# A change to a kernel

A Trainium2 kernel in Tile. Each change is traced through the code before it is run; then its result is given, and at the end why.

## The kernel

This version passes the check below. Parts that the changes do not touch are left out, as marked.

~~~python
import math
from contextlib import ExitStack
import concourse.bass as bass
import concourse.tile as tile
from concourse import mybir
from concourse.masks import make_identity
from concourse._compat import with_exitstack
F32 = mybir.dt.float32
I32 = mybir.dt.int32
U32 = mybir.dt.uint32
U8 = mybir.dt.uint8
AF = mybir.ActivationFunctionType
ALU = mybir.AluOpType
AX = mybir.AxisListType
P = 128
D = 512
KT = D // P
S = 64
HD = 128
NKV = 8
GQ = 4
CH = 512
NB = CH // S
NH = NB // 4
KB = 32
KH = S // KB
TT = CH // P
INTER = 1376
FG = 256
NSLOT = 128
BOT = 64
RDIM = 48
VB = 32
EPS = 1e-5
BIG = 3.0e38
@with_exitstack
def tile_xattn_ffn_2_layers(ctx: ExitStack, tc: tile.TileContext, a: dict, out: bass.AP):
    nc = tc.nc
    x_d = a["x"]
    NTOK = x_d.shape[0]
    NCH = NTOK // CH
    NT = NTOK // P
    const = ctx.enter_context(tc.tile_pool(name="const", bufs=1))
    xp = ctx.enter_context(tc.tile_pool(name="xp", bufs=1))
    wp = ctx.enter_context(tc.tile_pool(name="wp", bufs=2))
    ap_ = ctx.enter_context(tc.tile_pool(name="ap", bufs=2))
    sm = ctx.enter_context(tc.tile_pool(name="sm", bufs=2))
    psp = ctx.enter_context(tc.tile_pool(name="psp", bufs=6, space=bass.MemoryType.PSUM))
    def mm_tile(name):
        return psp.tile([P, CH], F32, tag="mm", name=name)
    def st_tile(name):
        return psp.tile([P, 2, CH], F32, tag="st", name=name, bufs=1)
    def m2_tile(name):
        return ap_.tile([P, CH], F32, tag="m2", name=name, bufs=4)
    def a8_tile(name):
        return ap_.tile([P, GQ, CH], F32, tag="a8", name=name, bufs=3)
    def w8_tile(name):
        return wp.tile([P, 4, CH], F32, tag="w8", name=name, bufs=3)
    def wkv_tile(name):
        return wp.tile([P, 2 * CH], F32, tag="wkv", name=name, bufs=2)
    def tmp_tile(name):
        return ap_.tile([P, 2, CH], F32, tag="tmp", name=name)
    def sp_tile(name):
        return ap_.tile([P, 2, CH], F32, tag="sp", name=name, bufs=2)
    x_sb, xnT, ctxT = [], [], []
    for c in range(NCH):
        x_sb.append(xp.tile([P, TT, D], F32, tag=f"x{c}", name=f"x{c}"))
        xnT.append(xp.tile([P, KT, CH], F32, tag=f"xnT{c}", name=f"xnT{c}"))
        ctxT.append(xp.tile([P, KT, CH], F32, tag=f"ctxT{c}", name=f"ctxT{c}"))
    def load_x(c, q):
        for t in range(TT):
            q.dma_start(x_sb[c][:, t, :], x_d[(c * TT + t) * P : (c * TT + t + 1) * P, :])
    def load_ctx(c, q):
        q.dma_start(
            ctxT[c], a["ctxT"][:, c * CH : (c + 1) * CH].rearrange("(k p) t -> p k t", p=P)
        )
    load_x(0, nc.scalar)
    cosT = const.tile([P, KH, 4, KB], F32, tag="cosT", name="cosT")
    sinT = const.tile([P, KH, 4, KB], F32, tag="sinT", name="sinT")
    ident = const.tile([P, P], F32, tag="ident", name="ident")
    make_identity(nc, ident)
    nhalf = const.tile([P, 16], F32, tag="nhalf", name="nhalf")
    nc.gpsimd.memset(nhalf, -0.5)
    neg = const.tile([P, 2], F32, tag="neg", name="neg")
    nc.gpsimd.memset(neg[:, 0:1], -1.0e9 * math.sqrt(HD))
    nc.gpsimd.memset(neg[:, 1:2], -BIG)
    sh = const.tile([P, 1], I32, tag="sh", name="sh")
    nc.gpsimd.iota(sh, pattern=[[0, 1]], base=0, channel_multiplier=1)
    nc.vector.tensor_scalar(sh, sh, 7, 2, ALU.bitwise_and, ALU.logical_shift_left)
    minv = const.tile([P, NCH, NH * KH, S], U8, tag="minv", name="minv")
    mraw = {}
    def load_mask(c):
        w = NH * KH * S
        mraw[c] = m2_tile(f"mraw{c}")
        nc.scalar.dma_start(mraw[c][:, 0:w], a["mask1"][:, c * w : (c + 1) * w])
    def mask_flags(c):
        w = NH * KH * S
        nc.vector.tensor_scalar(
            minv[:, c].rearrange("p f q -> p (f q)"), mraw[c][:, 0:w], 0.0, None, ALU.is_equal
        )
    mask0 = const.tile([P, KH, S], F32, tag="mask0", name="mask0")
    fold = const.tile([P, KB], F32, tag="fold", name="fold")
    nc.gpsimd.memset(fold, 0.0)
    for j in range(4):
        nc.vector.tensor_copy(fold[j * KB : (j + 1) * KB, :], ident[j * KB : (j + 1) * KB, j * KB : (j + 1) * KB])
    wqk = const.tile([P, 2], F32, tag="wqk", name="wqk")
    def key_weight():
        nc.vector.tensor_tensor(wqk[:, 0:1], wqk[:, 0:1], wqk[:, 1:2], ALU.mult)
    def rsqrt(dst, src):
        nc.gpsimd.tensor_tensor(dst, src, nhalf[:, : src.shape[-1]], ALU.pow)
    def layernorm(c, name, each=None):
        st = sm.tile([P, TT, 6], F32, tag="st", name=f"st{name}{c}")
        mv = sm.tile([P, TT, 2], F32, tag="mv", name=f"mv{name}{c}")
        ve = sm.tile([P, TT], F32, tag="ve", name=f"ve{name}{c}")
        rs = sm.tile([P, TT], F32, tag="rs", name=f"rs{name}{c}")
        for t in range(TT):
            nc.vector.bn_stats(st[:, t, :], x_sb[c][:, t, :])
            nc.vector.bn_aggr(mv[:, t, :], st[:, t, :])
        nc.vector.tensor_scalar(ve, mv[:, :, 1], EPS, None, ALU.add)
        rsqrt(rs, ve)
        for t in range(TT):
            xn = m2_tile(f"xn{name}{c}_{t}")
            ins = nc.vector.tensor_scalar(
                xn, x_sb[c][:, t, :], mv[:, t, 0:1], rs[:, t : t + 1], ALU.subtract, ALU.mult
            )
            pt = mm_tile(f"xt{name}{c}_{t}")
            for k in range(KT):
                nc.tensor.transpose(
                    pt[:, k * P : (k + 1) * P], xn[:, k * P : (k + 1) * P], ident
                )
            nc.scalar.copy(
                xnT[c][:, :, t * P : (t + 1) * P], pt.rearrange("p (k t) -> p k t", k=KT)
            )
            if each is not None:
                each(c, t, xn)
        return ins.ins
    def by_seq(t):
        return t.rearrange("p j t -> p (j t)").rearrange("p (b h q) -> p b h q", b=NB, h=GQ)
    def spread(name, cols):
        out = m2_tile(name)
        nc.vector.transpose(
            out.rearrange("p (g q) -> p g q", q=KB), cols.unsqueeze(2).to_broadcast([P, 16, KB])
        )
        return out
    def key_blocks(kT):
        return kT.rearrange("p (f e j k) -> p f e j k", f=NH, j=4, e=KH)
    class Attention:
        def __init__(self, layer):
            self.L = layer
            self.wq, self.wkv, self.wo = {}, {}, {}
            self.names = (
                ("L0_wq", "L0_wk", "L0_wv", "L0_wo")
                if layer == 0
                else ("L1_wqT", "L1_wkT", "L1_wvT", "L1_woT")
            )
        def load_in(self, g):
            self.load_kv(g)
            self.load_q(g)
        def load_q(self, g):
            w = w8_tile(f"wq{self.L}_{g}")
            nc.sync.dma_start(
                w,
                a[self.names[0]][:, g * GQ * HD : (g + 1) * GQ * HD].rearrange(
                    "(k p) n -> p k n", p=P
                ),
            )
            self.wq[g] = w
        def load_kv(self, g):
            kv = wkv_tile(f"wkv{self.L}_{g}").rearrange("p (k j n) -> p k j n", k=KT, j=2)
            for j, n in enumerate(self.names[1:3]):
                nc.sync.dma_start(
                    kv[:, :, j, :],
                    a[n][:, g * HD : (g + 1) * HD].rearrange("(k p) n -> p k n", p=P),
                )
            self.wkv[g] = kv
        def load_out(self, g):
            w = w8_tile(f"wo{self.L}_{g}")
            nc.sync.dma_start(
                w,
                a[self.names[3]][g * GQ * HD : (g + 1) * GQ * HD, :].rearrange(
                    "(h p) n -> p h n", p=P
                ),
            )
            self.wo[g] = w
        def project(self, g, c):
            return self.project0(g, c) if self.L == 0 else self.project1(g, c)
        def project0(self, g, c):
# ... lines 188 to 190 left out
            kT = ap_.tile([P, CH], F32, tag="kT", name=f"kT{n}")
            v = ap_.tile([P, TT, HD], F32, tag="v", name=f"v{n}")
            def project_v():
                ps = mm_tile(f"pv{n}")
                for t in range(TT):
                    for k in range(KT):
                        nc.tensor.matmul(
                            ps[:, t * HD : (t + 1) * HD],
                            ctxT[c][:, k, t * P : (t + 1) * P],
                            wkv[:, k, 1, :],
                            start=(k == 0),
                            stop=(k == KT - 1),
                        )
                nc.scalar.copy(v.rearrange("p t d -> p (t d)"), ps)
# ... lines 205 to 221 left out
                    def over(table, lo, hi):
                        flat = table[lo:hi].rearrange("p e j k -> p (e j k)")
                        return flat.unsqueeze(1).to_broadcast([hi - lo, NH, 4 * S])
# ... lines 225 to 228 left out
                    def over(table, lo, hi):
                        return table[lo:hi, :, 0].unsqueeze(1).to_broadcast([hi - lo, NB, KH, KB])
# ... lines 231 to 237 left out
        def project1(self, g, c):
# ... lines 239 to 241 left out
            kT = ap_.tile([P, CH], F32, tag="kT", name=f"kT{n}")
            v = ap_.tile([P, TT, HD], F32, tag="v", name=f"v{n}")
# ... lines 244 to 260 left out
            ks = sm.tile([P, TT], F32, tag="ks", name=f"ks{n}")
            nc.vector.tensor_reduce(ks, ksq, AX.X, ALU.add)
            kr = sm.tile([P, TT], F32, tag="kr", name=f"kr{n}")
# ... lines 264 to 268 left out
            part = sm.tile([P, GQ, NB * S // KB], F32, tag="part", name=f"part{n}")
# ... lines 270 to 292 left out
        def query_norms(self, g, c, part):
# ... lines 294 to 300 left out
            qs = sm.tile([P, 16], F32, tag="qs", name=f"qs{n}")
            qr = sm.tile([P, 16], F32, tag="qr", name=f"qr{n}")
# ... lines 303 to 305 left out
        def scores(self, g, c, state):
            n = f"{self.L}_{g}_{c}"
            qT, kT, _, part = state
            rb = None if part is None else self.query_norms(g, c, part)
            st = st_tile(f"S{n}")
            s5 = st.rearrange("p f (e w) -> p f e w", e=KH)
            for f in range(NH):
                for e in range(KH):
                    for j in range(4):
                        nc.tensor.matmul(
                            s5[j * KB : (j + 1) * KB, f, e],
                            kT[:, f, e, j],
                            qT[:, f * 4 + j].rearrange("p h q -> p (h q)"),
                            start=True,
                            stop=True,
                        )
            return st, rb
        def softmax(self, g, c, st, rb):
            n = f"{self.L}_{g}_{c}"
            W = GQ * S
            s5 = st.rearrange("p f (e w) -> p f e w", e=KH)
            def per_query(t):
                return t.rearrange("p (f w) -> p f w", f=NH).unsqueeze(2).to_broadcast([P, NH, KH, W])
            s = sp_tile(f"s{n}")
            sv = s.rearrange("p f (e w) -> p f e w", e=KH)
            if self.L == 0:
                sh4 = [P, NH * KH, GQ, S]
                nc.vector.copy_predicated(
                    st.rearrange("p f (e h q) -> p (f e) h q", e=KH, h=GQ),
                    minv[:, c].unsqueeze(2).to_broadcast(sh4),
                    neg[:, 0:1].unsqueeze(2).unsqueeze(3).to_broadcast(sh4),
                )
                src = s5
                scale = 1.0 / math.sqrt(HD)
            else:
                nc.vector.tensor_tensor(sv, s5, per_query(rb), ALU.mult)
                for f in range(NH):
                    sh4 = [P, KH, GQ, S]
                    sf = s[:, f].rearrange("p (e h q) -> p e h q", e=KH, h=GQ)
                    nc.gpsimd.tensor_tensor(
                        sf, sf, mask0.unsqueeze(2).to_broadcast(sh4), ALU.add
                    )
                src = sv
                scale = 1.0
            def over_keys(name, t, op):
                r = sm.tile([P, NH, KH, W // KB], F32, tag="r2", name=f"r2{name}")
                nc.vector.tensor_reduce(
                    r.rearrange("p f e g -> p (f e g)"),
                    t.rearrange("p f e (g q) -> p (f e g) q", q=KB),
                    AX.X,
                    op,
                    apply_transpose=True,
                )
                m = sm.tile([P, NH, W // KB], F32, tag="m1", name=f"m1{name}")
                nc.vector.tensor_tensor(m, r[:, :, 0], r[:, :, 1], op)
                return m.rearrange("p f g -> p (f g)")
            mx = over_keys(f"x{n}", src, ALU.max)
            nc.vector.tensor_tensor(sv, src, per_query(spread(f"mb{n}", mx)), ALU.subtract)
            sf = s.rearrange("p f w -> p (f w)")
            nc.scalar.activation(sf, sf, AF.Exp, scale=scale)
            sums = over_keys(f"s{n}", sv, ALU.add)
            nc.vector.reciprocal(sums, sums)
            ib = spread(f"ib{n}", sums)
            for f in range(NH):
                nc.gpsimd.tensor_tensor(
                    sv[:, f],
                    sv[:, f],
                    ib[:, f * W : (f + 1) * W].unsqueeze(1).to_broadcast([P, KH, W]),
                    ALU.mult,
                )
            return sv
        def values(self, g, c, state, probs):
            n = f"{self.L}_{g}_{c}"
            v = state[2].rearrange("p (f e) d -> p f e d", f=NH)
            W = GQ * S
            oT = a8_tile(f"oT{n}")
            o5 = oT.rearrange("p h (f j q) -> p j f h q", f=NH, j=4)
            po = [mm_tile(f"po{n}_{j}") for j in range(4)]
            for f in range(NH):
                for e in range(KH):
                    for j in range(4):
                        rows = slice(j * KB, (j + 1) * KB)
                        nc.tensor.matmul(
                            po[j][:, f * W : (f + 1) * W],
                            v[rows, f, e],
                            probs[rows, f, e],
                            start=(e == 0),
                            stop=(e == KH - 1),
                        )
            for j in range(4):
                nc.scalar.copy(o5[:, j], po[j].rearrange("p (f h q) -> p f h q", f=NH, h=GQ))
            return oT
        def output(self, g, c, oT):
            n = f"{self.L}_{g}_{c}"
            for t in (0, 2, 1, 3):
                ps = mm_tile(f"pout{n}_{t}")
                for h in range(GQ):
                    nc.tensor.matmul(
                        ps,
                        oT[:, h, t * P : (t + 1) * P],
                        self.wo[g][:, h, :],
                        start=(h == 0),
                        stop=(h == GQ - 1),
                    )
                nc.vector.tensor_tensor(x_sb[c][:, t, :], x_sb[c][:, t, :], ps, ALU.add)
        def start(self):
            self.state = self.project(0, 0)
        def run(self, hooks, joined, after):
            steps = [(g, c) for g in range(NKV) for c in range(NCH)]
            state = self.state
            before = None
            for i, (g, c) in enumerate(steps):
                for hook in hooks.get((g, c), ()):
                    hook()
                if c == 0 and g + 1 < NKV:
                    self.load_in(g + 1)
                if c == NCH - 1 and g + 1 < NKV:
                    self.load_out(g + 1)
                if before is not None:
                    oT = self.values(*before)
                st, rb = self.scores(g, c, state)
                if before is not None:
                    self.output(*before[:2], oT)
                probs = self.softmax(g, c, st, rb)
                done = before is not None and before[0] == NKV - 1
                if done:
                    joined(before[1])
                if i + 1 < len(steps):
                    nxt = self.project(*steps[i + 1])
                if done:
                    after(before[1])
                before, state = (g, c, state, probs), nxt
            self.output(*before[:2], self.values(*before))
            joined(before[1])
            after(before[1])
    R_GS, R_GZ, R_DS, R_DZ = 0, 32, 64, 96
    NG, NGD = a["scales_gu"].shape[0], a["scales_down"].shape[0]
    ffn = {}
    def ffn_constants():
        sz = const.tile([P, 2 * INTER], F32, tag="c11", name="sz")
        oh = const.tile([P, INTER], F32, tag="oh", name="oh")
        gi = tmp_tile("gi0")
        gi2 = tmp_tile("gi1")
        pidx = const.tile([P, 1], F32, tag="pidx", name="pidx")
        qz = m2_tile("qz").bitcast(U32)
        zi = m2_tile("zi").bitcast(U32)
        nc.scalar.dma_start(sz[R_GS : R_GS + NG, :], a["scales_gu"])
        nc.scalar.dma_start(sz[R_DS : R_DS + NGD, 0:D], a["scales_down"])
        for base, cnt, name in ((R_GZ, NG, "qzeros_gu"), (R_DZ, NGD, "qzeros_down")):
            w = a[name].shape[1]
            rows = slice(base, base + cnt)
            nc.scalar.dma_start(qz[rows, 0:w], a[name])
            zv = sz[rows, 0 : 8 * w].rearrange("p (w e) -> p w e", e=8)
            for e in range(8):
                nc.vector.tensor_scalar(
                    zi[rows, 0:w],
                    qz[rows, 0:w],
                    4 * e,
                    15,
                    ALU.logical_shift_right,
                    ALU.bitwise_and,
                )
                nc.vector.tensor_copy(zv[:, :, e], zi[rows, 0:w])
        for base, cnt, name in (
            (R_GS, NG, "g_idx_gu"),
            (R_GZ, NG, "g_idx_gu"),
            (R_DS, NGD, "g_idx_down"),
            (R_DZ, NGD, "g_idx_down"),
        ):
            rows = slice(base, base + cnt)
            total = a[name].shape[1]
            nc.gpsimd.iota(
                pidx[rows],
                pattern=[[0, 1]],
                base=0,
                channel_multiplier=1,
                allow_small_or_imprecise_dtypes=True,
            )
            for at, gt in ((0, gi), (2 * CH, gi2)):
                w = min(2 * CH, total - at)
                if w <= 0:
                    continue
                gv = gt.rearrange("p j t -> p (j t)")[rows, 0:w].bitcast(I32)
                o = oh[rows, at : at + w]
                nc.scalar.dma_start(gv, a[name][0:1, at : at + w].to_broadcast([cnt, w]))
                nc.vector.tensor_scalar(o, gv, 0.0, float(cnt), ALU.is_lt, ALU.mult)
                nc.vector.tensor_tensor(o, o, gv, ALU.add)
                nc.vector.tensor_scalar(o, o, 0.0, float(cnt - 1), ALU.max, ALU.min)
                nc.vector.tensor_scalar(o, o, pidx[rows], None, ALU.is_equal)
        ffn["sz"], ffn["oh"] = sz, oh
    groups = [(f, min(FG, INTER - f)) for f in range(0, INTER, FG)]
    wgu, wd = {}, {}
    def ffn_tiles(i):
        f0, fw = groups[i]
        return [(f, min(P, f0 + fw - f)) for f in range(f0, f0 + fw, P)]
    def ffn_load(i):
        f0, fw = groups[i]
        w = w8_tile(f"wgu{i}").rearrange("p k (j f) -> p k j f", j=2)
        for k in range(KT):
            for j in range(2):
                nc.sync.dma_start(
                    w[:, k, j, 0:fw].bitcast(U32),
                    a["qweight_gu"][16 * k : 16 * k + 16, j * INTER + f0 : j * INTER + f0 + fw]
                    .unsqueeze(1)
                    .to_broadcast([16, 8, fw]),
                )
        wgu[i] = w
        d = wkv_tile(f"wd{i}").rearrange("p (t n) -> p t n", t=2)
        for t, (f, w_) in enumerate(ffn_tiles(i)):
            nc.sync.dma_start(
                d[0:w_, t, :].bitcast(U32),
                a["qweight_down"][f // 8 : (f + w_) // 8, :]
                .unsqueeze(1)
                .to_broadcast([w_ // 8, 8, D]),
            )
        wd[i] = d
    def dequant(w, sc_ps, z_ps):
        wi = w.bitcast(U32)
        nc.vector.scalar_tensor_tensor(w, wi, 1.0, z_ps, ALU.subtract, ALU.subtract)
        nc.vector.tensor_tensor(w, w, sc_ps, ALU.mult)
    def nibbles(w, rows):
        wi = w.bitcast(U32)
        nc.vector.tensor_scalar(
            wi, wi, sh[0:rows, :].bitcast(U32), 15, ALU.logical_shift_right, ALU.bitwise_and
        )
    def ffn_dequant(i):
        f0, fw = groups[i]
        sz, oh = ffn["sz"], ffn["oh"]
        w, d = wgu[i], wd[i]
        for k in range(KT):
            nibbles(w[:, k, :, 0:fw], P)
            pp = [mm_tile(f"pgz{i}_{k}_{side}") for side in range(2)]
            for side, base in enumerate((R_GS, R_GZ)):
                rows = slice(base, base + NG)
                nc.tensor.matmul(
                    pp[side][:, 0 : 2 * fw],
                    oh[rows, k * P : (k + 1) * P],
                    sz[rows, :].rearrange("p (j f) -> p j f", j=2)[:, :, f0 : f0 + fw],
                    start=True,
                    stop=True,
                )
            pv = [x[:, 0 : 2 * fw].rearrange("p (j f) -> p j f", j=2) for x in pp]
            dequant(w[:, k, :, 0:fw], pv[0], pv[1])
        for t, (f, w_) in enumerate(ffn_tiles(i)):
            nibbles(d[0:w_, t, :], w_)
            pp = [mm_tile(f"pdz{i}_{t}_{side}") for side in range(2)]
            for side, base in enumerate((R_DS, R_DZ)):
                rows = slice(base, base + NGD)
                nc.tensor.matmul(
                    pp[side][0:w_, :], oh[rows, f : f + w_], sz[rows, 0:D], start=True, stop=True
                )
            dequant(d[0:w_, t, :], pp[0][0:w_, :], pp[1][0:w_, :])
    def ffn_up(i, c):
        hT = a8_tile(f"hT{i}_{c}")
        w = wgu[i]
        for t, (f, w_) in enumerate(ffn_tiles(i)):
            ps = []
            for j in range(2):
                p = mm_tile(f"pgu{i}_{c}_{t}_{j}")
                for k in range(KT):
                    nc.tensor.matmul(
                        p[0:w_, :],
                        w[:, k, j, t * P : t * P + w_],
                        xnT[c][:, k, :],
                        start=(k == 0),
                        stop=(k == KT - 1),
                    )
                ps.append(p)
            nc.scalar.activation(hT[0:w_, t, :], ps[0][0:w_, :], AF.Silu)
            nc.vector.tensor_tensor(hT[0:w_, t, :], hT[0:w_, t, :], ps[1][0:w_, :], ALU.mult)
        return hT
    def ffn_down(i, c, hT):
        tiles = ffn_tiles(i)
        for tk in range(TT):
            p = mm_tile(f"pd{i}_{c}_{tk}")
            for t, (f, w_) in enumerate(tiles):
                nc.tensor.matmul(
                    p,
                    hT[0:w_, t, tk * P : (tk + 1) * P],
                    wd[i][0:w_, t, :],
                    start=(t == 0),
                    stop=(t == len(tiles) - 1),
                )
            nc.vector.tensor_tensor(x_sb[c][:, tk, :], x_sb[c][:, tk, :], p, ALU.add)
    def ffn_run(hooks, joined, last):
        steps = [(i, c) for i in range(len(groups)) for c in range(NCH)]
        pending = None
        def down():
            ffn_down(*pending)
            if pending[0] == len(groups) - 1:
                joined(pending[1])
        for i, c in steps:
            hT = ffn_up(i, c)
            if pending is not None:
                down()
            pending = (i, c, hT)
            if c == 0 and i + 1 < len(groups):
                ffn_load(i + 1)
            if c == 1 and i + 1 < len(groups):
                ffn_dequant(i + 1)
            for hook in hooks.get((i, c), ()):
                hook()
        last()
        down()
    mem = {}
    def mem_constants():
        fc = const.tile([P, 2 * INTER], F32, tag="c11", name="fc")
        tp = a8_tile("memtmp").rearrange("p a b -> p (a b)")
        at = [0, 0]
        def carve(which, rows, width):
            src = (fc, tp)[which]
            s = src[0:rows, at[which] : at[which] + width]
            at[which] += width
            return s
        q = nc.scalar
        mem["wq"] = carve(0, P, KT * BOT).rearrange("p (k n) -> p k n", k=KT)
        mem["wu1"] = carve(0, P, KT * P).rearrange("p (k n) -> p k n", k=KT)
        mem["v3"] = carve(0, P, D)
        mem["m2"] = carve(0, BOT, 2 * NSLOT)
        mem["lr"] = carve(0, P, NSLOT)
        for n in ("wu2", "bu1", "gw", "gb", "bu2"):
            mem[n] = carve(0, P, 1)
        keys = carve(1, BOT, NSLOT)
        wr = carve(1, RDIM, BOT)
        wrT = carve(1, BOT, RDIM)
        rk = carve(1, RDIM, NSLOT)
        valT = carve(1, P, KT * NSLOT).rearrange("p (k n) -> p k n", k=KT)
        wvd = carve(1, P, KT * VB).rearrange("p (k n) -> p k n", k=KT)
        wvu = carve(1, VB, D)
        v2 = carve(1, VB, NSLOT)
        q.dma_start(mem["wq"], a["WqT"].rearrange("(k p) n -> p k n", p=P))
        q.dma_start(mem["wu1"], a["Wu1T"].rearrange("(k p) n -> p k n", p=P))
        q.dma_start(mem["lr"], a["log_rel"].to_broadcast([P, NSLOT]))
        q.dma_start(mem["wu2"], a["Wu2T"])
        q.dma_start(mem["bu1"], a["bu1"])
        q.dma_start(mem["gw"], a["gate_w1"].to_broadcast([P, 1]))
        q.dma_start(mem["gb"], a["gate_bias"].to_broadcast([P, 1]))
        q.dma_start(mem["bu2"], a["bu2"].to_broadcast([P, 1]))
        q.dma_start(keys, a["keysT"])
        q.dma_start(wr, a["Wr"])
        q.dma_start(wrT, a["WrT"])
        q.dma_start(valT, a["valuesT"].rearrange("(k p) n -> p k n", p=P))
        q.dma_start(wvd, a["WvdT"].rearrange("(k p) n -> p k n", p=P))
        q.dma_start(wvu, a["WvuT"])
        p = mm_tile("prk")
        nc.tensor.matmul(p[0:RDIM, 0:NSLOT], wrT, keys, start=True, stop=True)
        nc.vector.tensor_copy(rk, p[0:RDIM, 0:NSLOT])
        p = mm_tile("pm2")
        nc.tensor.matmul(p[0:BOT, 0:NSLOT], wr, rk, start=True, stop=True)
        nc.vector.tensor_copy(mem["m2"][:, 0:NSLOT], p[0:BOT, 0:NSLOT])
        nc.vector.tensor_copy(mem["m2"][:, NSLOT : 2 * NSLOT], keys)
        p = mm_tile("pv2")
        for k in range(KT):
            nc.tensor.matmul(
                p[0:VB, 0:NSLOT], wvd[:, k, :], valT[:, k, :], start=(k == 0), stop=(k == KT - 1)
            )
        nc.vector.tensor_copy(v2, p[0:VB, 0:NSLOT])
        p = mm_tile("pv3")
        nc.tensor.matmul(p, v2, wvu, start=True, stop=True)
        nc.vector.tensor_copy(mem["v3"], p)
        mem["vst"] = const.tile([P, NT, 2], F32, tag="vst", name="vst")
        mem["lrn"] = const.tile([P, NT], F32, tag="lrn", name="lrn")
    def mem_each(c, t, xn):
        g = c * TT + t
        st = sm.tile([P, 6], F32, tag="st2", name=f"st2_{g}")
        nc.vector.bn_stats(st, xn)
        nc.vector.bn_aggr(mem["vst"][:, g, :], st)
        nc.gpsimd.tensor_tensor(x_sb[c][:, t, :], x_sb[c][:, t, :], xn, ALU.add)
    def mem_weights(c):
        py = mm_tile(f"pqy_{c}")
        for k in range(KT):
            nc.tensor.matmul(
                py[0:BOT, :], mem["wq"][:, k, :], xnT[c][:, k, :], start=(k == 0), stop=(k == KT - 1)
            )
        qy = m2_tile(f"qy{c}")
        nc.vector.tensor_copy(qy[0:BOT, :], py[0:BOT, :])
        p = mm_tile(f"pu1_{c}")
        for k in range(KT):
            nc.tensor.matmul(
                p, mem["wu1"][:, k, :], xnT[c][:, k, :], start=(k == 0), stop=(k == KT - 1)
            )
        pr = st_tile(f"pr{c}").rearrange("p j (t n) -> p (j t) n", t=2)
        for t in range(TT):
            nc.tensor.matmul(
                pr[:, t, :], qy[0:BOT, t * P : (t + 1) * P], mem["m2"], start=True, stop=True
            )
        gT = m2_tile(f"gT{c}")
        nc.scalar.activation(gT, p, AF.Gelu_apprx_tanh, bias=mem["bu1"])
        pl = mm_tile(f"pl{c}")
        for t in range(TT):
            nc.tensor.matmul(
                pl[:, t : t + 1], gT[:, t * P : (t + 1) * P], mem["wu2"], start=True, stop=True
            )
        nc.vector.tensor_copy(mem["lrn"][:, c * TT : (c + 1) * TT], pl[:, 0:TT])
        bc = [P, TT, NSLOT]
        lr = mem["lr"].unsqueeze(1).to_broadcast(bc)
        r, rr, att = (xnT[c][:, k, :].rearrange("p (t n) -> p t n", t=TT) for k in range(3))
        nc.vector.scalar_tensor_tensor(
            r, pr[:, :, 0:NSLOT], 1.0 / math.sqrt(RDIM), lr, ALU.mult, ALU.add
        )
        nc.vector.scalar_tensor_tensor(
            att, pr[:, :, NSLOT : 2 * NSLOT], 1.0 / math.sqrt(BOT), lr, ALU.mult, ALU.add
        )
        top = sm.tile([P, TT, 8], F32, tag="top", name=f"top{c}")
        for t in range(TT):
            nc.vector.max(top[:, t, :], r[:, t, :])
            nc.vector.match_replace(rr[:, t, :], top[:, t, :], r[:, t, :], -BIG)
        left = sm.tile([P, TT, NSLOT], U8, tag="left", name=f"left{c}", bufs=1)
        nc.vector.tensor_tensor(left, rr, r, ALU.is_equal)
        nc.vector.copy_predicated(
            att, left, neg[:, 1:2].unsqueeze(2).to_broadcast(bc)
        )
        mx = sm.tile([P, TT], F32, tag="mx", name=f"mmx{c}")
        sums = sm.tile([P, TT], F32, tag="sums", name=f"msum{c}")
        nc.vector.tensor_reduce(mx, att, AX.X, ALU.max)
        nc.vector.tensor_tensor(att, att, mx.unsqueeze(2).to_broadcast(bc), ALU.subtract)
        nc.scalar.activation(att, att, AF.Exp)
        nc.vector.tensor_reduce(sums, att, AX.X, ALU.add)
        nc.vector.reciprocal(sums, sums)
        nc.vector.tensor_tensor(att, att, sums.unsqueeze(2).to_broadcast(bc), ALU.mult)
        mem["att", c] = att
    def mem_values(c):
        att = mem["att", c]
        pt = mm_tile(f"pwt{c}")
        for t in range(TT):
            nc.tensor.transpose(pt[:, t * P : (t + 1) * P], att[:, t, :], ident)
        wT = m2_tile(f"wT{c}")
        nc.scalar.copy(wT, pt)
        for t in range(TT):
            p = mm_tile(f"paux{c}_{t}")
            nc.tensor.matmul(p, wT[:, t * P : (t + 1) * P], mem["v3"], start=True, stop=True)
            if c < NCH - 1:
                nc.scalar.copy(xnT[c][:, t, :], p)
            mem["aux", c, t] = p if c == NCH - 1 else xnT[c][:, t, :]
    def g_tile(n, w):
        return sm.tile([P, w], F32, tag=f"g_{n}", name=f"g_{n}", bufs=1)
    def mem_mean():
        ones = m2_tile("ones")[:, 0:P]
        nc.gpsimd.memset(ones, 1.0)
        lv, rec = g_tile("lv", NT), g_tile("rec", 1)
        nc.scalar.activation(lv, mem["vst"][:, :, 1], AF.Ln, bias=1.0)
        p = mm_tile("plv")
        nc.tensor.matmul(p[:, 0:NT], ones, lv, start=True, stop=True)
        nc.vector.tensor_reduce(rec, p[:, 0:NT], AX.X, ALU.add)
        nc.vector.tensor_scalar(rec, rec, 1.0 / NTOK, 1e-6, ALU.mult, ALU.add)
        nc.vector.reciprocal(rec, rec)
        mem["lv"], mem["rec"] = lv, rec
    def mem_gate(name, c0, c1):
        cols = slice(c0 * TT, c1 * TT)
        u, sg, gate = (g_tile(f"{n}{name}", (c1 - c0) * TT) for n in ("u", "sg", "gate"))
        nc.vector.tensor_scalar(u, mem["lv"][:, cols], mem["rec"], 0.5, ALU.mult, ALU.mult)
        nc.scalar.activation(sg, mem["lrn"][:, cols], AF.Sigmoid, bias=mem["bu2"])
        nc.vector.scalar_tensor_tensor(u, sg, 2.5, u, ALU.mult, ALU.add)
        nc.vector.tensor_scalar(u, u, 0.0, 5.0, ALU.max, ALU.min)
        nc.vector.tensor_scalar(u, u, 0.5, 1.0 / 1.5, ALU.subtract, ALU.mult)
        nc.vector.tensor_scalar(u, u, 0.0, 1.0, ALU.max, ALU.min)
        nc.vector.tensor_scalar(u, u, mem["gw"], mem["gb"], ALU.mult, ALU.add)
        nc.scalar.activation(sg, u, AF.Sigmoid)
        nc.vector.scalar_tensor_tensor(gate, sg, 0.05, sg, ALU.is_ge, ALU.mult)
        for c in range(c0, c1):
            o4 = a8_tile(f"o{c}")
            for t in range(TT):
                g = c * TT + t
                col = g - c0 * TT
                o = o4[:, t, :]
                aux, by, x = mem["aux", c, t], gate[:, col : col + 1], x_sb[c][:, t, :]
                if t % 2 == 0 or c == NCH - 1:
                    nc.vector.scalar_tensor_tensor(o, aux, by, x, ALU.mult, ALU.add)
                else:
                    nc.scalar.activation(o, aux, AF.Copy, scale=by)
                    nc.gpsimd.tensor_tensor(o, o, x, ALU.add)
                q = nc.sync if t % 2 == 0 else nc.scalar
                q.dma_start(out[g * P : (g + 1) * P, :], o)
    att0, att1 = Attention(0), Attention(1)
    last = NCH - 1
    att0.load_kv(0)
    load_ctx(0, nc.sync)
    att0.load_q(0)
    nc.scalar.dma_start(cosT, a["cosT"])
    nc.scalar.dma_start(sinT, a["sinT"])
    load_mask(0)
    att0.load_out(0)
    for c in range(1, NCH):
        load_ctx(c, nc.sync)
        load_x(c, nc.scalar)
    for j in range(4):
        nc.scalar.dma_start(mask0[j * KB : (j + 1) * KB], a["mask0"])
    nc.scalar.dma_start(wqk[:, 0:1], a["q_norm"])
    nc.scalar.dma_start(wqk[:, 1:2], a["k_norm"])
    first = layernorm(0, "a")
    att0.start()
    def behind_first(c):
        with tc.issue_after(first):
            mask_flags(c)
            if c == 0:
                key_weight()
            if c < last:
                load_mask(c + 1)
                layernorm(c + 1, "a")
    att0.run(
        {
            **{(0, c): [lambda c=c: behind_first(c)] for c in range(NCH)},
            (1, 0): [ffn_constants],
            (NKV - 1, 0): [lambda: ffn_load(0)],
            (NKV - 1, last): [lambda: ffn_dequant(0)],
        },
        lambda c: layernorm(c, "b"),
        lambda c: None,
    )
    ffn_run(
        {(len(groups) - 1, 0): [lambda: att1.load_in(0), lambda: att1.load_out(0)]},
        lambda c: layernorm(c, "c"),
        att1.start,
    )
    att1.run(
        {(1, 0): [mem_constants]},
        lambda c: (mem_values(c - 1) if c > 0 else None, layernorm(c, "d", mem_each)),
        mem_weights,
    )
    mem_mean()
    mem_gate("a", 0, last)
    mem_values(last)
    mem_gate("b", last, NCH)
def kernel(**inputs):
    import numpy as np
    import concourse.bacc as bacc
    from concourse.bass_utils import run_bass_kernel_spmd as run
    i = {k: np.asarray(v) for k, v in inputs.items()}
    B, S_, D_ = i["x"].shape
    dim = np.arange(0, HD, 2, dtype=np.float32)
    inv = (np.float32(1.0) / np.float32(10000.0) ** (dim / np.float32(HD))).astype(np.float32)
    ang = inv[:, None] * np.arange(S_, dtype=np.float32)[None, :]
    cos, sin = np.cos(ang).astype(np.float32), np.sin(ang).astype(np.float32)
    def tables(t):
        keys = np.broadcast_to(t.reshape(-1, KH, 1, KB), (HD, KH, 4, KB))
        return keys.reshape(HD, KH, 4, KB)
    arrays = {
# ... lines 843 to 860 left out
        "qzeros_gu": i["L0_ffn_qzeros_gu"],
        "scales_gu": i["L0_ffn_scales_gu"],
        "g_idx_gu": i["L0_ffn_g_idx_gu"].reshape(1, -1),
        "qweight_down": i["L0_ffn_qweight_down"],
        "qzeros_down": i["L0_ffn_qzeros_down"],
        "scales_down": i["L0_ffn_scales_down"],
        "g_idx_down": i["L0_ffn_g_idx_down"].reshape(1, -1),
        "L1_wqT": i["L1_xattn_q_proj_w"].T,
        "L1_wkT": i["L1_xattn_k_proj_w"].T,
# ... lines 870 to 890 left out
    for name, arr in arrays.items():
        arr = np.ascontiguousarray(arr)
        feeds[f"in_{name}"] = arr
        aps[name] = nc.dram_tensor(
            f"in_{name}", arr.shape, mybir.dt.from_np(arr.dtype), kind="ExternalInput"
        ).ap()
    out = nc.dram_tensor("out_0", (B * S_, D_), F32, kind="ExternalOutput").ap()
# ... lines 898 to 902 left out
~~~

## The check

Each version is built for the chip and then run in the instruction-level simulator with its race detector on. The run must end, and the outputs must be finite and agree with the reference within bounds. A version can fail by a data race, a semaphore race, a deadlock, NaN or inf, wrong values, a read of memory that it has not written, or a refusal by the build. The simulator fills memory that was never written with NaN and refuses most reads of bytes that still belong to an earlier tile. Tile gives a tile its slot at its first write; tiles of one tag take their slots in the order in which the code first writes them, while other ready work may be reordered; a deadlock over slots is found when the kernel is built.

## Change 1, to the kernel above

~~~diff
--- before.py
+++ after.py
@@ -6,6 +6,7 @@
 from concourse.masks import make_identity
 from concourse._compat import with_exitstack
 F32 = mybir.dt.float32
+BF16 = mybir.dt.bfloat16
 I32 = mybir.dt.int32
 U32 = mybir.dt.uint32
 U8 = mybir.dt.uint8
@@ -108,7 +109,8 @@
         nc.vector.tensor_tensor(wqk[:, 0:1], wqk[:, 0:1], wqk[:, 1:2], ALU.mult)
     def rsqrt(dst, src):
         nc.gpsimd.tensor_tensor(dst, src, nhalf[:, : src.shape[-1]], ALU.pow)
-    def layernorm(c, name, each=None):
+    norms = {}
+    def norm_stats(c, name):
         st = sm.tile([P, TT, 6], F32, tag="st", name=f"st{name}{c}")
         mv = sm.tile([P, TT, 2], F32, tag="mv", name=f"mv{name}{c}")
         ve = sm.tile([P, TT], F32, tag="ve", name=f"ve{name}{c}")
@@ -118,6 +120,9 @@
             nc.vector.bn_aggr(mv[:, t, :], st[:, t, :])
         nc.vector.tensor_scalar(ve, mv[:, :, 1], EPS, None, ALU.add)
         rsqrt(rs, ve)
+        norms[c] = mv, rs
+    def norm_apply(c, name, each=None):
+        mv, rs = norms[c]
         for t in range(TT):
             xn = m2_tile(f"xn{name}{c}_{t}")
             ins = nc.vector.tensor_scalar(
@@ -410,7 +415,7 @@
                 nc.vector.tensor_tensor(x_sb[c][:, t, :], x_sb[c][:, t, :], ps, ALU.add)
         def start(self):
             self.state = self.project(0, 0)
-        def run(self, hooks, joined, after):
+        def run(self, hooks, joined, after, between=lambda c: None):
             steps = [(g, c) for g in range(NKV) for c in range(NCH)]
             state = self.state
             before = None
@@ -424,6 +429,8 @@
                 if before is not None:
                     oT = self.values(*before)
                 st, rb = self.scores(g, c, state)
+                if g == NKV - 1 and c > 1:
+                    between(c - 2)
                 if before is not None:
                     self.output(*before[:2], oT)
                 probs = self.softmax(g, c, st, rb)
@@ -435,22 +442,49 @@
                 if done:
                     after(before[1])
                 before, state = (g, c, state, probs), nxt
-            self.output(*before[:2], self.values(*before))
+            oT = self.values(*before)
+            between(NCH - 2)
+            self.output(*before[:2], oT)
             joined(before[1])
-            after(before[1])
     R_GS, R_GZ, R_DS, R_DZ = 0, 32, 64, 96
     NG, NGD = a["scales_gu"].shape[0], a["scales_down"].shape[0]
     ffn = {}
     def ffn_constants():
-        sz = const.tile([P, 2 * INTER], F32, tag="c11", name="sz")
-        oh = const.tile([P, INTER], F32, tag="oh", name="oh")
-        gi = tmp_tile("gi0")
-        gi2 = tmp_tile("gi1")
-        pidx = const.tile([P, 1], F32, tag="pidx", name="pidx")
+        sz = const.tile([P, 2 * INTER], BF16, tag="sz", name="sz")
+        oh = const.tile([P, INTER], BF16, tag="oh", name="oh")
+        pidx = const.tile([P, 3], F32, tag="pidx", name="pidx")
+        for base, cnt, parts in ((R_GS, NG, 3), (R_GZ, NG, 1), (R_DS, NGD, 3), (R_DZ, NGD, 1)):
+            rows = slice(base, base + parts * cnt)
+            idx, p1, p2 = (pidx[rows, k : k + 1] for k in range(3))
+            nc.gpsimd.iota(
+                idx,
+                pattern=[[0, 1]],
+                base=0,
+                channel_multiplier=1,
+                allow_small_or_imprecise_dtypes=True,
+            )
+            nc.vector.tensor_scalar(p1, idx, float(cnt), -1.0, ALU.is_ge, ALU.mult)
+            nc.vector.tensor_scalar(p2, idx, float(2 * cnt), -1.0, ALU.is_ge, ALU.mult)
+            for p_ in (p1, p2):
+                nc.vector.scalar_tensor_tensor(idx, p_, float(cnt), idx, ALU.mult, ALU.add)
+        for base, cnt, name in ((R_GS, NG, "scales_gu"), (R_DS, NGD, "scales_down")):
+            rows = slice(base, base + 3 * cnt)
+            _, p1, p2 = (pidx[rows, k : k + 1] for k in range(3))
+            total = a[name].shape[1]
+            for at in range(0, total, CH):
+                w = min(CH, total - at)
+                s = tmp_tile(f"{name}{at}")
+                v, part = s[rows, 0, 0:w], s[:, 1, :].bitcast(BF16)[rows, 0:w]
+                for k in range(3):
+                    nc.scalar.dma_start(
+                        s[base + k * cnt : base + (k + 1) * cnt, 0, 0:w], a[name][:, at : at + w]
+                    )
+                for by in (p1, p2):
+                    nc.vector.tensor_copy(part, v)
+                    nc.vector.scalar_tensor_tensor(v, part, by, v, ALU.mult, ALU.add)
+                nc.vector.tensor_copy(sz[rows, at : at + w], v)
         qz = m2_tile("qz").bitcast(U32)
         zi = m2_tile("zi").bitcast(U32)
-        nc.scalar.dma_start(sz[R_GS : R_GS + NG, :], a["scales_gu"])
-        nc.scalar.dma_start(sz[R_DS : R_DS + NGD, 0:D], a["scales_down"])
         for base, cnt, name in ((R_GZ, NG, "qzeros_gu"), (R_DZ, NGD, "qzeros_down")):
             w = a[name].shape[1]
             rows = slice(base, base + cnt)
@@ -466,32 +500,27 @@
                     ALU.bitwise_and,
                 )
                 nc.vector.tensor_copy(zv[:, :, e], zi[rows, 0:w])
-        for base, cnt, name in (
-            (R_GS, NG, "g_idx_gu"),
-            (R_GZ, NG, "g_idx_gu"),
-            (R_DS, NGD, "g_idx_down"),
-            (R_DZ, NGD, "g_idx_down"),
+        for base, cnt, parts, name in (
+            (R_GS, NG, 3, "g_idx_gu"),
+            (R_GZ, NG, 1, "g_idx_gu"),
+            (R_DS, NGD, 3, "g_idx_down"),
+            (R_DZ, NGD, 1, "g_idx_down"),
         ):
-            rows = slice(base, base + cnt)
+            rows = slice(base, base + parts * cnt)
             total = a[name].shape[1]
-            nc.gpsimd.iota(
-                pidx[rows],
-                pattern=[[0, 1]],
-                base=0,
-                channel_multiplier=1,
-                allow_small_or_imprecise_dtypes=True,
-            )
-            for at, gt in ((0, gi), (2 * CH, gi2)):
-                w = min(2 * CH, total - at)
-                if w <= 0:
-                    continue
-                gv = gt.rearrange("p j t -> p (j t)")[rows, 0:w].bitcast(I32)
-                o = oh[rows, at : at + w]
-                nc.scalar.dma_start(gv, a[name][0:1, at : at + w].to_broadcast([cnt, w]))
+            for at in range(0, total, CH):
+                w = min(CH, total - at)
+                gt = tmp_tile(f"{name}{base}_{at}")
+                gv, o = gt[rows, 0, 0:w].bitcast(I32), gt[rows, 1, 0:w]
+                nc.scalar.dma_start(
+                    gv, a[name][0:1, at : at + w].to_broadcast([parts * cnt, w])
+                )
                 nc.vector.tensor_scalar(o, gv, 0.0, float(cnt), ALU.is_lt, ALU.mult)
                 nc.vector.tensor_tensor(o, o, gv, ALU.add)
                 nc.vector.tensor_scalar(o, o, 0.0, float(cnt - 1), ALU.max, ALU.min)
-                nc.vector.tensor_scalar(o, o, pidx[rows], None, ALU.is_equal)
+                nc.vector.tensor_scalar(
+                    oh[rows, at : at + w], o, pidx[rows, 0:1], None, ALU.is_equal
+                )
         ffn["sz"], ffn["oh"] = sz, oh
     groups = [(f, min(FG, INTER - f)) for f in range(0, INTER, FG)]
     wgu, wd = {}, {}
@@ -535,8 +564,7 @@
         for k in range(KT):
             nibbles(w[:, k, :, 0:fw], P)
             pp = [mm_tile(f"pgz{i}_{k}_{side}") for side in range(2)]
-            for side, base in enumerate((R_GS, R_GZ)):
-                rows = slice(base, base + NG)
+            for side, rows in enumerate((slice(R_GS, R_GS + 3 * NG), slice(R_GZ, R_GZ + NG))):
                 nc.tensor.matmul(
                     pp[side][:, 0 : 2 * fw],
                     oh[rows, k * P : (k + 1) * P],
@@ -549,8 +577,7 @@
         for t, (f, w_) in enumerate(ffn_tiles(i)):
             nibbles(d[0:w_, t, :], w_)
             pp = [mm_tile(f"pdz{i}_{t}_{side}") for side in range(2)]
-            for side, base in enumerate((R_DS, R_DZ)):
-                rows = slice(base, base + NGD)
+            for side, rows in enumerate((slice(R_DS, R_DS + 3 * NGD), slice(R_DZ, R_DZ + NGD))):
                 nc.tensor.matmul(
                     pp[side][0:w_, :], oh[rows, f : f + w_], sz[rows, 0:D], start=True, stop=True
                 )
@@ -596,6 +623,8 @@
                 joined(pending[1])
         for i, c in steps:
             hT = ffn_up(i, c)
+            for hook in hooks.get((i, c), ()):
+                hook()
             if pending is not None:
                 down()
             pending = (i, c, hT)
@@ -603,13 +632,11 @@
                 ffn_load(i + 1)
             if c == 1 and i + 1 < len(groups):
                 ffn_dequant(i + 1)
-            for hook in hooks.get((i, c), ()):
-                hook()
         last()
         down()
     mem = {}
     def mem_constants():
-        fc = const.tile([P, 2 * INTER], F32, tag="c11", name="fc")
+        fc = const.tile([P, KT * (BOT + P) + D + 3 * NSLOT + 5], F32, tag="fc", name="fc")
         tp = a8_tile("memtmp").rearrange("p a b -> p (a b)")
         at = [0, 0]
         def carve(which, rows, width):
@@ -715,6 +742,9 @@
         nc.vector.copy_predicated(
             att, left, neg[:, 1:2].unsqueeze(2).to_broadcast(bc)
         )
+        mem["att", c] = att
+    def mem_softmax(c):
+        att, bc = mem["att", c], [P, TT, NSLOT]
         mx = sm.tile([P, TT], F32, tag="mx", name=f"mmx{c}")
         sums = sm.tile([P, TT], F32, tag="sums", name=f"msum{c}")
         nc.vector.tensor_reduce(mx, att, AX.X, ALU.max)
@@ -723,7 +753,6 @@
         nc.vector.tensor_reduce(sums, att, AX.X, ALU.add)
         nc.vector.reciprocal(sums, sums)
         nc.vector.tensor_tensor(att, att, sums.unsqueeze(2).to_broadcast(bc), ALU.mult)
-        mem["att", c] = att
     def mem_values(c):
         att = mem["att", c]
         pt = mm_tile(f"pwt{c}")
@@ -753,46 +782,54 @@
     def mem_gate(name, c0, c1):
         cols = slice(c0 * TT, c1 * TT)
         u, sg, gate = (g_tile(f"{n}{name}", (c1 - c0) * TT) for n in ("u", "sg", "gate"))
+        def sigmoid(src):
+            nc.scalar.activation(sg, src, AF.Exp, scale=-1.0)
+            nc.vector.tensor_scalar(sg, sg, 1.0, None, ALU.add)
+            nc.vector.reciprocal(sg, sg)
+        nc.vector.tensor_scalar(u, mem["lrn"][:, cols], mem["bu2"], -85.0, ALU.add, ALU.max)
+        sigmoid(u)
         nc.vector.tensor_scalar(u, mem["lv"][:, cols], mem["rec"], 0.5, ALU.mult, ALU.mult)
-        nc.scalar.activation(sg, mem["lrn"][:, cols], AF.Sigmoid, bias=mem["bu2"])
         nc.vector.scalar_tensor_tensor(u, sg, 2.5, u, ALU.mult, ALU.add)
         nc.vector.tensor_scalar(u, u, 0.0, 5.0, ALU.max, ALU.min)
         nc.vector.tensor_scalar(u, u, 0.5, 1.0 / 1.5, ALU.subtract, ALU.mult)
         nc.vector.tensor_scalar(u, u, 0.0, 1.0, ALU.max, ALU.min)
         nc.vector.tensor_scalar(u, u, mem["gw"], mem["gb"], ALU.mult, ALU.add)
-        nc.scalar.activation(sg, u, AF.Sigmoid)
+        nc.vector.tensor_scalar(u, u, -85.0, None, ALU.max)
+        sigmoid(u)
         nc.vector.scalar_tensor_tensor(gate, sg, 0.05, sg, ALU.is_ge, ALU.mult)
+        mem["gate", name] = gate
+    def mem_out(name, c0, c1):
+        gate = mem["gate", name]
         for c in range(c0, c1):
             o4 = a8_tile(f"o{c}")
             for t in range(TT):
                 g = c * TT + t
                 col = g - c0 * TT
                 o = o4[:, t, :]
-                aux, by, x = mem["aux", c, t], gate[:, col : col + 1], x_sb[c][:, t, :]
-                if t % 2 == 0 or c == NCH - 1:
-                    nc.vector.scalar_tensor_tensor(o, aux, by, x, ALU.mult, ALU.add)
-                else:
-                    nc.scalar.activation(o, aux, AF.Copy, scale=by)
-                    nc.gpsimd.tensor_tensor(o, o, x, ALU.add)
+                nc.vector.scalar_tensor_tensor(
+                    o, mem["aux", c, t], gate[:, col : col + 1], x_sb[c][:, t, :], ALU.mult, ALU.add
+                )
                 q = nc.sync if t % 2 == 0 else nc.scalar
                 q.dma_start(out[g * P : (g + 1) * P, :], o)
     att0, att1 = Attention(0), Attention(1)
     last = NCH - 1
     att0.load_kv(0)
-    load_ctx(0, nc.sync)
     att0.load_q(0)
+    load_ctx(0, nc.scalar)
     nc.scalar.dma_start(cosT, a["cosT"])
     nc.scalar.dma_start(sinT, a["sinT"])
     load_mask(0)
-    att0.load_out(0)
     for c in range(1, NCH):
-        load_ctx(c, nc.sync)
-        load_x(c, nc.scalar)
+        load_x(c, nc.sync)
+        load_ctx(c, nc.scalar)
+        if c == 1:
+            att0.load_out(0)
     for j in range(4):
         nc.scalar.dma_start(mask0[j * KB : (j + 1) * KB], a["mask0"])
     nc.scalar.dma_start(wqk[:, 0:1], a["q_norm"])
     nc.scalar.dma_start(wqk[:, 1:2], a["k_norm"])
-    first = layernorm(0, "a")
+    norm_stats(0, "a")
+    first = norm_apply(0, "a")
     att0.start()
     def behind_first(c):
         with tc.issue_after(first):
@@ -801,7 +838,8 @@
                 key_weight()
             if c < last:
                 load_mask(c + 1)
-                layernorm(c + 1, "a")
+                norm_stats(c + 1, "a")
+                norm_apply(c + 1, "a")
     att0.run(
         {
             **{(0, c): [lambda c=c: behind_first(c)] for c in range(NCH)},
@@ -809,23 +847,33 @@
             (NKV - 1, 0): [lambda: ffn_load(0)],
             (NKV - 1, last): [lambda: ffn_dequant(0)],
         },
-        lambda c: layernorm(c, "b"),
-        lambda c: None,
+        lambda c: norm_stats(c, "b"),
+        lambda c: norm_apply(c, "b"),
     )
     ffn_run(
-        {(len(groups) - 1, 0): [lambda: att1.load_in(0), lambda: att1.load_out(0)]},
-        lambda c: layernorm(c, "c"),
-        att1.start,
+        {
+            (0, 0): [lambda: norm_apply(last, "b")],
+            (len(groups) - 1, 0): [lambda: att1.load_in(0), lambda: att1.load_out(0)],
+            **{(len(groups) - 1, c): [lambda c=c: norm_apply(c - 2, "c")] for c in range(2, NCH)},
+        },
+        lambda c: norm_stats(c, "c"),
+        lambda: (norm_apply(last - 1, "c"), att1.start()),
     )
     att1.run(
-        {(1, 0): [mem_constants]},
-        lambda c: (mem_values(c - 1) if c > 0 else None, layernorm(c, "d", mem_each)),
-        mem_weights,
+        {(0, 1): [lambda: norm_apply(last, "c")], (1, 0): [mem_constants]},
+        lambda c: (mem_values(c - 1) if c > 0 else None, norm_stats(c, "d")),
+        lambda c: (norm_apply(c, "d", mem_each), mem_weights(c)),
+        mem_softmax,
     )
+    norm_apply(last, "d", mem_each)
+    mem_weights(last)
     mem_mean()
     mem_gate("a", 0, last)
+    mem_softmax(last)
     mem_values(last)
+    mem_out("a", 0, last)
     mem_gate("b", last, NCH)
+    mem_out("b", last, NCH)
 def kernel(**inputs):
     import numpy as np
     import concourse.bacc as bacc
~~~

### Trace

1. Hunks in order.
- `BF16` is added.
- `layernorm` splits into `norm_stats` (tags st, mv, ve, rs, bufs 2) and `norm_apply` (m2, mm, xnT).
- `run` gains `between` and loses the final `after`.
- `ffn_constants`: `sz` and `oh` become bf16, `pidx` becomes [P,3], scales go in as three parts via `tmp` tiles.
- `ffn_dequant`: scale rows widen to `3 * NG` and `3 * NGD`.
- `ffn_run`: hooks move before `down()`.
- `fc` gets its own tag and width.
- `mem_softmax` splits from `mem_weights`.
- `mem_gate` uses Exp; `mem_out` splits off.
- Load queues and the top-level call order change.

2. Left out: project0, project1, query_norms, part of kernel; NG, NGD and NCH come from input shapes that are not printed. Loops are run with NCH=4, last=3.

3. Does `fc` hold its carves? 256+512+512+256+128+5 = 1669. The width is 4·192+512+384+5 = 1669, an exact fit. Space: the old c11 and oh took 11008+5504 = 16512 B; the new sz, oh and fc take 5504+2752+6676 = 14932 B. SBUF use falls.

4. Is `pidx` right? The iota gives idx 0..3cnt−1 on `rows`. `p1` is −1 where idx≥cnt, `p2` is −1 where idx≥2cnt, and both are computed before idx changes. For cnt=4: idx 2 stays 2, idx 5 gives 5−4=1, idx 11 gives 11−4−4=3. For parts=1 both flags are zero. Column 0 is the group number.

5. Does the split rebuild the scale? Three DMAs fill `s[base + k*cnt : base + (k+1)*cnt, 0, 0:w]`, exactly the `rows` that `v` reads. `part` lies in `s[:, 1, :]`, disjoint from `v`, and is written by `tensor_copy(part, v)` before its read.
- First band: both flags zero, sz = bf16(v) = hi.
- Second band: v−hi, then unchanged, sz = mid.
- Third band: v−hi−mid, sz = lo.
The one-hot selects the same group in all three bands, so the matmul sums hi+mid+lo in fp32 PSUM, about 24 bits. Chunks of scales_gu (2752 wide) run at=0, …, 2560 with w=192 last and cover every column read. Zero points 0..15 and one-hot 0/1 are exact in bf16.

6. Are the operands legal? All vector operands and the pointer scalars `by` and `pidx[rows, 0:1]` start at the same `base` (0, 32, 64, 96). Both matmul operands are bf16 and start at `base`; the output stays an F32 `mm_tile`. The two sides write separate tiles `pp[0]`, `pp[1]`, so the two row tiles use different banks; the Trainium skill page "PSUM — Partial Sum Buffer" says that different row tiles cannot access the same bank at the same time. On a builder flag for bf16 matmul inputs, the Trainium skill does not say; the accumulator here is fp32.

7. Do the widened bands overlap the zero rows? Scale rows are 0..3NG−1 below `R_GZ`=32 and 64..64+3NGD−1 below `R_DZ`=96. This needs NG ≤ 10 and NGD ≤ 10. At NGD=10 the last row is 93. At NGD=11 row 96 would be shared: the later zero pass overwrites `sz` and `oh` there, and the scale matmul would add group 0's zero point, giving wrong values. Above 21 the slice leaves 128 partitions. The clamp `ALU.min` with `cnt - 1` fits a count such as 1376//128 = 10, but the printed lines do not fix NGD. The question stays open on a shape, not on a shown fault.

8. Norm "b". Steps (7,1), (7,2), (7,3) call `joined` then `after` for c=0,1,2. The tail calls `norm_stats(3,"b")`. Hook (0,0) of `ffn_run` applies it, before `ffn_up(0,3)` reads `xnT[3]` and before `ffn_down(0,3)` alters `x_sb[3]`. Every xnT is fresh at its first read.

9. Norm "c". There are 6 groups (5·256+96), the last i=5.
- (5,1): `down` gives stats 0.
- (5,2): apply 0, then stats 1.
- (5,3): apply 1, then stats 2.
- `last()`: apply 2, `project(0,0)` reads `xnT[0]`; the final `down` gives stats 3.
- att1 hook (0,1) applies 3; `project(0,3)` is traced in step (0,2), after it, and `output(0,3)` later still.
Each apply follows `ffn_up(5,c)` of its chunk. At most two mv/rs tiles are alive, within bufs 2. With NCH=2, `project(0,1)` would precede the hook; the `c > 1` test in `run` points to more chunks.

10. Do the earlier hooks deadlock on slots? At (5,0) `load_kv(0)` asks for a wkv slot while `wd4` and `wd5` hold both. `wd4` is released by `ffn_down(4,3)`, traced just after. That call needs hT(4,3), `wd4` and mm tiles, none behind the waiting sync DMA, so the slot frees. For w8: `wgu4` is free after `ffn_up(4,3)`, leaving `wgu5`, wq, wo in three slots. No cycle forms.

11. Memory stage.
- (7,1): stats 0, apply 0, `mem_weights(0)` sets `mem["att", 0]`.
- (7,2): `between(0)` softmax 0, then `mem_values(0)`, stats 1, apply 1, weights 1.
- (7,3): `between(1)`, values 1, weights 2.
- Tail: `between(2)`, `mem_values(2)`, stats 3; then apply 3, weights 3, mean, gate a, softmax 3, values 3.
Softmax precedes values for every chunk, once each. `vst` is complete before `mem_mean`, and `lrn` columns before each gate. The single-slot `pr` tile is fully read inside `mem_weights`, before the next `scores`.

12. Tail slots. `mem_values(3)` keeps four paux banks of six until `mem_out("b")`; `mem_out("a")` and `mem_gate("b")` take no mm tile. Four `o4` tiles share three a8 slots, freed by the output DMAs. `scalar_tensor_tensor` has one PSUM input at most. The removed ScalarE/GpSimd branch carried only Tile-made waits.

13. Sigmoid. `u` is clamped at −85, so exp(85) ≈ 8.2e36 stays finite and 1/(1+e) is right. `sg` is read by the ×2.5 line before the second `sigmoid` overwrites it; `u` is rewritten only after the Exp read it, an order Tile's tracking enforces.

14. `tmp` tiles in `ffn_constants` are each written, read and released in turn, so two slots suffice. The reordered loads still write every x, ctxT and `wo[0]` before use.

15. Weighing. No fault is certain on the printed lines. The possible ones, in order met: a build check on the bf16 matmul (step 6), then the row-96 overlap if NGD exceeds 10 (step 7). The riskiest new scheduled access is the late `norm_apply(last, "c")`, closed by `{(0, 1): [lambda: norm_apply(last, "c")]` running before `project(0,3)`. The forecast is a pass.

Verdict before the run: it passes the check (chance of passing: 66 in 100).

### Result

The version passed the check.

## Why change 1 passed

A near version produced NaN or inf:

~~~text
NonfiniteError: dt.float32@g_ua_13341_set:[[12, 128], [1, 12]]_acted has 635 nonfinite elements, 41.34114583333333%
~~~

From that version to this one:

~~~diff
--- before.py
+++ after.py
@@ -787,5 +787,5 @@
             nc.vector.tensor_scalar(sg, sg, 1.0, None, ALU.add)
             nc.vector.reciprocal(sg, sg)
-        nc.vector.tensor_scalar(u, mem["lrn"][:, cols], mem["bu2"], None, ALU.add)
+        nc.vector.tensor_scalar(u, mem["lrn"][:, cols], mem["bu2"], -85.0, ALU.add, ALU.max)
         sigmoid(u)
         nc.vector.tensor_scalar(u, mem["lv"][:, cols], mem["rec"], 0.5, ALU.mult, ALU.mult)
@@ -795,4 +795,5 @@
         nc.vector.tensor_scalar(u, u, 0.0, 1.0, ALU.max, ALU.min)
         nc.vector.tensor_scalar(u, u, mem["gw"], mem["gb"], ALU.mult, ALU.add)
+        nc.vector.tensor_scalar(u, u, -85.0, None, ALU.max)
         sigmoid(u)
         nc.vector.scalar_tensor_tensor(gate, sg, 0.05, sg, ALU.is_ge, ALU.mult)
~~~

The most fragile place is the new `sigmoid` in `mem_gate`. It builds 1/(1+e^(−u)) from `nc.scalar.activation(sg, src, AF.Exp, scale=-1.0)`, so a very negative `u` overflows fp32. Overflow starts near u = −88.7, and `mem["lrn"]` plus `mem["bu2"]` has no bound in the code.

The two clamps at −85, one before each Exp, keep it right; the first is `nc.vector.tensor_scalar(u, mem["lrn"][:, cols], mem["bu2"], -85.0, ALU.add, ALU.max)`. With it the largest value is exp(85) ≈ 8.2e36, finite, and the reciprocal, about 1.2e-37, exceeds the true sigmoid of a clamped input by at most that amount.

The near version lacked both clamps. Its message names `g_ua`, the `u` tile of `mem_gate("a", 0, last)`, 128 by 12, with 635 of 1536 activation results nonfinite. The message does not say which Exp; the first is likely, since it comes first and the second takes a value clamped to [0, 1] before `gw` and `gb`. Whether the second clamp is needed alone: not run.

The rule comes from the message: the check stops on a nonfinite value on the way, although 1/(1+inf) would give 0. The kernel before the change used `AF.Sigmoid`, which has no such intermediate. How the chip treats the overflow: not run.

The trace in hindsight. Step 13 decided it: it found the −85 clamp and exp(85) ≈ 8.2e36, though step 15 ranked other risks above it. The pass settles step 6 (the build takes the bf16 matmuls) and step 7 (the tripled scale bands do not disturb the zero rows for these shapes). The width 12 in the message is 3·TT, which confirms NCH = 4, a guess in steps 2 and 9. Steps 7 and 9 rested on unprinted shapes; step 9 also rested on the left-out `project1`.

To carry over. When `AF.Sigmoid` is replaced by Exp with `scale=-1.0`, an add and a reciprocal, check that the Exp input is clamped above about −88, so that the intermediate stays finite in fp32.
